# A change to a kernel

A Trainium2 kernel in raw Bass. Each change is traced through the code before it is run; then its result is given, and at the end why.

## The inputs

From the reference program:

~~~python
kernel_name = 'mk_perceiver_d2_seqx_r4_61d74f'
~~~

The reference program's inputs, by name, type and shape:

~~~text
x: float32 [1, 256, 1024]
ctx_4096: float32 [1, 4096, 1024]
mask_BxSxS2_ff0: float32 [1, 256, 4096]
L0_xattn_Wq: float32 [1536, 1024]
L0_xattn_Wk: float32 [384, 1024]
L0_xattn_Wv: float32 [384, 1024]
L0_xattn_Wo: float32 [1024, 1536]
L0_attn_wq: float32 [1024, 1024]
L0_attn_wk: float32 [256, 1024]
L0_attn_wv: float32 [256, 1024]
L0_attn_wo: float32 [1024, 1024]
L0_ffn_packed_weight: int32 [1024, 128]
L0_ffn_scale: float32 [1024, 8]
L0_ffn_bias: float32 [1024]
L1_xattn_wq: float32 [1024, 4096]
L1_xattn_wk: float32 [1024, 1024]
L1_xattn_wv: float32 [1024, 1024]
L1_xattn_wo: float32 [4096, 1024]
L1_attn_Lambda_ri: float32 [64, 2]
L1_attn_p_ri: float32 [64, 2]
L1_attn_q_ri: float32 [64, 2]
L1_attn_Vc_ri: float32 [64, 64, 2]
L1_attn_Ct_ri: float32 [1, 64, 2]
L1_attn_Bp: float32 [64, 1]
L1_attn_D: float32 [1]
L1_attn_log_step: float32 [1]
L1_ffn_gate_w: float32 [16, 1024]
L1_ffn_w_gate_up: float32 [16, 512, 1024]
L1_ffn_w_down: float32 [16, 1024, 256]
L1_ffn_shared_w_gate_up: float32 [2048, 1024]
L1_ffn_shared_w_down: float32 [1024, 1024]
~~~

## The kernel

This version passes the check below. Parts that the changes do not touch are left out, as marked.

~~~python
from contextlib import ExitStack
import concourse.bass as bass
import numpy as np
from concourse import mybir
F32 = mybir.dt.float32
F32R = mybir.dt.float32r
I32 = mybir.dt.int32
ALU = mybir.AluOpType
ACT = mybir.ActivationFunctionType
AX_X = mybir.AxisListType.X
P = 128
TOK = 256
TT = TOK // P
D = 1024
KC = D // P
CTX = 4096
CHUNK = 512
NCHUNK = CTX // CHUNK
GROUP = 2048
# ... lines 20 to 25 left out
EXPERTS, INTER = 16, 256
# ... lines 27 to 29 left out
NIBBLES = 8
QT0, KT0 = H0 * HD0 // P, KV0 * HD0 // P
G_Q0, G_WO0, G_QKV, G_WOA, G_Q1, G_WO1 = QT0 // 2, 2 * QT0 // 4, 3 * KC // 4, 2 * KC // 4, H1 // 2, 2 * H1 // 4
# ... lines 33 to 35 left out
        self.name, self.per, self.groups, self.start, self.base, self.latent = name, per, groups, start, base, latent
# ... lines 37 to 50 left out
class Attention:
    def __init__(self, name, heads, kv, hd, keys):
        self.name, self.H, self.KV, self.hd, self.S = name, heads, kv, hd, keys
        self.per = heads // kv
        self.chunks = [min(CHUNK, keys - c) for c in range(0, keys, CHUNK)]
# ... lines 56 to 67 stand in the diff
    A0 = Attention("a0", H0, KV0, HD0, S0)
    A1 = Attention("a1", H1, KV1, HD1, S1)
    P0 = Projection("p0", KT0 + 4, 3, 0, 0, KT0 + TT)
    PK = Projection("pk", KV1, 4, P0.end, P0.base + 3 + 2 * NCHUNK, 0)
    PV = Projection("pv", 8, 4, PK.end, PK.base + 4 + 2 * NCHUNK, 0)
    def dram(name, shape):
        return nc.dram_tensor(name, shape, F32, kind="Internal").ap()
# ... lines 75 to 87 left out
    with root:
        def sb(stack, name, shape, dt=F32):
            return stack.enter_context(nc.sbuf_tensor(name, shape, dt))
        sems = {}
        def sem(name):
            if name not in sems:
                sems[name] = root.enter_context(nc.semaphore(name))
            return sems[name]
        x_res = sb(root, "x_res", [P, TT, D])
        ident = sb(root, "ident", [P, P])
        zero = sb(root, "zero", [P, 512])
        stats = sb(root, "stats", [P, TT, 2, 6])
        mv = sb(root, "mean_var", [P, TT, 2])
        nrm = sb(root, "norm_steps", [P, 4, TT])
        with ExitStack() as s_x:
            xTh = sb(s_x, "xT_high", [P, KC, TOK], F32R)
            xTl = sb(s_x, "xT_low", [P, KC, TOK], F32R)
            stage = sb(s_x, "stage", [P, 2, GROUP])
# ... lines 106 to 139 left out
            with ExitStack() as s:
# ... lines 141 to 149 left out
                    qkv = sb(r, "qkv", [P, TT, 1536])
# ... lines 151 to 163 left out
                with ExitStack() as r:
                    packed = sb(r, "packed", [P, D], I32)
                    scale_b = sb(r, "scales", [P, D])
                    bias_b = sb(r, "bias", [P, D])
# ... lines 168 to 176 left out
                with ExitStack() as r:
# ... lines 178 to 183 left out
                    toep_l = sb(r, "toeplitz_low", [P, D], F32R)
# ... lines 185 to 190 stand in the diff
                    comb = sb(r, "combine", [P, TT, EXPERTS])
                    combT = sb(r, "combineT", [EXPERTS, TOK])
# ... lines 193 to 224 left out
        pb = root.enter_context(nc.psum_tensor("banks", [P, 8, 512], F32))
# ... lines 226 to 231 left out
        BASE, n = {}, PV.base + 4 + 2 * NCHUNK
# ... lines 233 to 235 left out
        USED, n = {}, 0
# ... lines 237 to 242 left out
        def load_group(sp, at, i, dst, src):
            if not (isinstance(i, int) and at + 2 * i < 2):
                sp.wait_ge(sem("group_low"), at + 2 * i - 1)
            sp.dma_start(dst, src).then_inc(half(at % 2), 16)
        def high_group(act, at, i, dst, src):
            act.wait_ge(half(at % 2), 16 * (at // 2 + i + 1))
            act.activation(dst, src, ACT.Copy).then_inc(sem("group_high"), 1)
        def low_group(dve, at, i, dst, src, high):
# ... lines 251 to 257 stand in the diff
            weights_used(act, name, i, s)
            at, i = (BASE[name] + s, i) if at is None else (at, 0)
            high_group(act, at, i, wh[:, s], stage[:, at % 2])
        def low_weights(dve, name, i, s, at=None):
            at, i = (BASE[name] + s, i) if at is None else (at, 0)
            low_group(dve, at, i, wl[:, s], stage[:, at % 2], wh[:, s])
# ... lines 264 to 273 left out
        def stage_half(at):
            return stage[:, at % 2]
# ... lines 276 to 304 left out
        def item_before(p, i, r, part=None):
            if part == "latent":
                n, per = p.first(NCHUNK - 2) + p.per + r, p.per
# ... lines 308 to 315 left out
            return p.first(i) - p.per + last_in(p.per, r)
        def last_in(per, slot):
# ... lines 318 to 325 stand in the diff
                if p is PK:
                    if isinstance(i, int) and i == 0:
                        sp.wait_ge(sem("xT_banks"), 4)
                    if not isinstance(i, int) or i >= 2:
                        sp.wait_ge(sem("prj_out"), PK.first(i - 1))
                    sp.dma_start(rope_t[:, s], t["rope_k"][i]).then_inc(sem(f"table_loaded{s}"), 16)
# ... lines 332 to 334 left out
            def other_chunks(p):
                chunk(p, 1, 1)
                with sp.Fori(1, NCHUNK // 2) as j:
                    for s in range(2):
                        chunk(p, 2 * j + s, s)
            def stream(name, pairs, start=0):
                with sp.Fori(start, pairs) as i:
                    for s in range(2):
                        load_group(sp, BASE[name] + s, i, stage[:, (BASE[name] + s) % 2], t["w_" + name][2 * i + s])
# ... lines 344 to 350 stand in the diff
                        if kind == "q":
# ... lines 352 to 369 left out
            def output_weights(name, a, tiles_d):
                order, w = output_order(a)
                for n, (kind, g) in enumerate(order):
# ... lines 373 to 376 left out
                    else:
                        load_group(sp, at, 0, stage[:, at % 2], t["w_" + name][g])
# ... lines 379 to 384 stand in the diff
                sp.dma_start(dst[:], t[name]).then_inc(sem("s4_loaded"), 16)
            sp.dma_start(s_step[:, 0:1], t["log_step"].partition_broadcast(P)).then_inc(sem("s4_loaded"), 16)
            for n in range(2):
# ... lines 388 to 392 left out
                if n == 0:
                    sp.wait_ge(sem("zeroed"), 1)
                    sp.dma_start(kern_d[0:P].unsqueeze(0), zero[0:1, 0:P]).then_inc(sem("s4_zeros_out"), 16)
# ... lines 396 to 399 left out
            for p in (PK, PV):
                chunk(p, 0, 0)
                for g in range(p.groups):
                    matrix_in(p, g)
                other_chunks(p)
            for s in range(2):
                load_group(sp, BASE["q0"] + s, 0, stage[:, (BASE["q0"] + s) % 2], t["w_q0"][s])
            phase(sp, 1)
            stream("q0", G_Q0 // 2, 1)
            phase(sp, 2)
            for s in range(4):
# ... lines 411 to 413 left out
            attention(A0, q0_heads, k0_heads, v0_d)
            phase(sp, 3)
            heads_stored(A0)
            output_weights("wo0", A0, o0_tiles)
            sp.wait_ge(sem("wo0_added"), 2)
            sp.dma_start(sa_cs[:], t["rope_self"]).then_inc(sem("self_tables"), 16)
            sp.dma_start(causal[:], t["causal"]).then_inc(sem("self_tables"), 16)
            stream("qkv", G_QKV // 2)
            stream("woa", G_WOA // 2)
            sp.wait_ge(sem("xT_low"), 4 * 3)
            sp.dma_start(packed[:], t["packed"]).then_inc(sem("ffn_loaded"), 16)
            for g in range(D // P):
                n = P // NIBBLES
                sp.dma_start(scale_b[n * g:n * g + n, :], t["scaleT"][g].partition_broadcast(n)).then_inc(sem("ffn_loaded"), 16)
            sp.dma_start(bias_b[:], t["bias"].partition_broadcast(P)).then_inc(sem("ffn_loaded"), 16)
            sp.wait_ge(sem("ffn_added"), 2)
            sp.dma_start(q1_t[:], t["rope_q"]).then_inc(sem("q1_table_loaded"), 16)
            stream("q1", G_Q1 // 2)
            phase(sp, 4)
            for s in range(2):
                sp.wait_ge(sem(f"q1_stored{s}"), 16 * (G_Q1 // 2))
            attention(A1, q1_d, k1_d, v1_d)
# ... lines 436 to 446 left out
            for k in range(TT):
                sp.wait_ge(sem("out_ready"), k + 1)
                sp.dma_start(out.rearrange("o (a p) d -> p (o a) d", p=P)[:, k], x_res[:, k]).then_inc(sem("out_stored"), 16)
            sp.wait_ge(sem("out_stored"), 16 * TT)
        @block.gpsimd
        def _(pool):
            pool.memset(zero[:], 0.0).then_inc(sem("zeroed"), 1)
# ... lines 454 to 464 left out
            def p0_item(i, r):
                src = prj_o[:, r % 4]
                if r < KT0:
                    return k0_d[r, :, bass.ds(i * CHUNK, CHUNK)], src
                return v0_v[:, :, bass.ds(i * 4 + r - KT0, 1), :].rearrange("p k t d -> p (k t) d"), \
                    src[:, 0:KV0 * HD0].rearrange("p (k d) -> p k d", k=KV0)
# ... lines 471 to 503 left out
            def attention(a):
                b = abuf[a.name]
                last_k, last_v = a.NC, a.NH
# ... lines 507 to 513 stand in the diff
                        if first and m == 0:
                            pool.wait_ge(sem(a.name + "_item_split"), n)
# ... lines 516 to 535 left out
                        pool.wait_ge(sem(a.name + "_item_high"), g * a.N + n + 1)
                        pool.tensor_tensor(low, src, high, ALU.subtract).then_inc(sem(a.name + "_item_split"), 1)
# ... lines 538 to 547 left out
            attention(A1)
# ... lines 549 to 555 stand in the diff
                for j in range(4):
                    act.wait_ge(sem("xT_banks"), 4 * n + j + 1)
                    act.activation(xTh[:, 2 * j:2 * j + 2, :], pb[:, bank + j, :].rearrange("p (k n) -> p k n", k=2),
                                   ACT.Copy).then_inc(sem("xT_high"), 1)
            def split(p, i, s):
                if isinstance(i, int) and i < 2:
                    before = {"p0": None, "pk": P0, "pv": PK}[p.name]
                    if before:
                        act.wait_ge(sem("prj_item"), used(before, NCHUNK - 2 + i))
# ... lines 565 to 572 left out
            def prj_copy(p, i, r, width, part=None):
                n = p.first(NCHUNK - 1) - p.latent + r if part else p.first(i) + r
                before = slot_before(p, i, r, part)
# ... lines 576 to 591 left out
            def chunk(p, i, items=None):
                for r in items or range(p.per):
                    item(p, i, r)
# ... lines 595 to 599 left out
            def stream(name, pairs):
                with act.Fori(1, pairs) as i:
                    for s in range(2):
                        high_weights(act, name, i, s)
# ... lines 604 to 612 left out
            def attention(a, o_d):
                b = abuf[a.name]
                halves = [w // TOK for w in a.chunks]
# ... lines 616 to 631 left out
                def row_copy(v, j):
# ... lines 633 to 635 left out
                    act.activation(b["bc"][0:a.hd, :], pb[0:a.hd, 6 + j % 2, TOK:2 * TOK], ACT.Copy)\
                        .then_inc(sem(a.name + "_row_copied"), 1)
# ... lines 638 to 644 stand in the diff
                def head(v, j, first=False):
# ... lines 646 to 656 left out
                with act.Fori(1, a.KV) as g:
                    for j in range(4):
# ... lines 659 to 670 stand in the diff
# ... lines 671 to 697 left out
            def q0_item(i, s, first=False):
                act.wait_ge(sem("weights_used"), USED["q0"] + 2 * i + s + 1)
# ... lines 700 to 715 left out
# ... lines 716 to 722 stand in the diff
                for k in range(TT):
                    ins = act.activation(qkv[:, k, 512 * n:512 * n + 512], pb[:, 4 + 2 * (n % 2) + k, :], ACT.Copy)
                ins.then_inc(sem("qkv_out"), 1)
            def queries_copy(n):
                for b in (2 * n, 2 * n + 1):
                    act.wait_ge(sem("sq_banks"), b + 1)
                    act.activation(sqT[:, 2 * b:2 * b + 2, :], pb[:, b, :].rearrange("p (k n) -> p k n", k=2),
# ... lines 730 to 742 stand in the diff
# ... lines 743 to 756 left out
            for g in range(KVA):
# ... lines 758 to 760 left out
                act.activation(spT[:, g % 2, 0], pb[:, 3, :], ACT.Copy)
                act.activation(spT[:, g % 2, 1], pb[:, 4, :], ACT.Copy).then_inc(sem("self_pT_a"), 1)
# ... lines 763 to 785 stand in the diff
            with act.Fori(1, G_Q1 // 2 - 1) as i:
# ... lines 787 to 794 left out
# ... lines 795 to 813 stand in the diff
                    if not (isinstance(x, int) and x == 0):
                        act.wait_ge(sem("silu_used"), 2 * x + k - 1)
                    act.activation(sg[:, k], pb[:, 4 + 2 * par + k, 0:TOK], ACT.Sigmoid).then_inc(sem("sigmoid"), 1)
                for k in range(2):
                    act.wait_ge(sem("activated"), 2 * x + k + 1)
                    act.activation(ach[:, par, k], acf[:, k], ACT.Copy).then_inc(sem("activated_high"), 1)
# ... lines 820 to 833 left out
        def _(dve):
            done = [0]
            def link(ins):
# ... lines 837 to 848 stand in the diff
                link(dve.reciprocal(nrm[:, 1, :], nrm[:, 1, :]))
                link(dve.tensor_tensor(nrm[:, 2, :], nrm[:, 1, :], nrm[:, 1, :], ALU.mult))
                link(dve.tensor_tensor(nrm[:, 2, :], nrm[:, 2, :], nrm[:, 0, :], ALU.mult))
                link(dve.tensor_scalar(nrm[:, 2, :], nrm[:, 2, :], -0.5, 1.5, ALU.mult, ALU.add))
                link(dve.tensor_tensor(nrm[:, 2, :], nrm[:, 2, :], nrm[:, 1, :], ALU.mult))
                for k in range(TT):
# ... lines 855 to 863 stand in the diff
                    dve.tensor_tensor(xTl[:, 2 * j:2 * j + 2, :], pb[:, bank + j, :].rearrange("p (k n) -> p k n", k=2),
                                      xTh[:, 2 * j:2 * j + 2, :], ALU.subtract).then_inc(sem("xT_low"), 1)
# ... lines 866 to 871 left out
            def rope(m, before, out, src, table, cosine, swapped, dst, stored):
                dve.wait_ge(sem("swapped"), m + 1)
                if not (isinstance(before, int) and before == 0):
                    dve.wait_ge(sem(out), before)
# ... lines 876 to 880 left out
                dve.tensor_tensor(dst, cosine, swapped, ALU.add).then_inc(sem(out), 1)
# ... lines 882 to 887 left out
            def output_weights(name, a, high, low):
                order, w = output_order(a)
# ... lines 890 to 897 left out
            def add_product(name, halves, groups):
                for n in range(halves):
                    dve.wait_ge(sem("weights_used"), USED[name] + groups // halves * (n + 1))
                    for k in range(TT):
# ... lines 902 to 908 stand in the diff
# ... lines 909 to 935 left out
                def recip(v, j):
                    p = j % 2
                    dve.wait_ge(sem(a.name + "_exp"), v * a.NC + a.NC)
                    dve.tensor_reduce(b["rs"][:, p], b["sm"][:, p], AX_X, ALU.add).then_inc(sem(a.name + "_recip"), 1)
# ... lines 940 to 951 left out
                def head(v, g, j, first=False, last=False):
                    for c in range(a.NC):
# ... lines 954 to 956 left out
                        if c == 1 and not first:
                            before = 2 * g + (j - 1) // 2
# ... lines 959 to 976 stand in the diff
# ... lines 977 to 1025 left out
            def s4_roots():
# ... lines 1027 to 1075 left out
                link(dve.tensor_tensor(s_g[:, 2], s_g[:, 2], s_g[:, 3], ALU.add))
# ... lines 1077 to 1088 stand in the diff
            xT_low(0, bank=4)
# ... lines 1090 to 1116 left out
            with dve.Fori(1, G_Q0 // 2) as i:
                for s in range(2):
                    low_weights(dve, "q0", i, s)
            phase(dve, 2)
# ... lines 1121 to 1128 stand in the diff
                lo, heads = 16 * n, 16 if n < 2 else KVA
# ... lines 1130 to 1142 left out
                    link(ins)
# ... lines 1144 to 1155 stand in the diff
                for j in range(2, GA):
# ... lines 1157 to 1198 left out
            self_normalise(KVA - 1)
# ... lines 1200 to 1213 stand in the diff
                                       ALU.arith_shift_right))
# ... lines 1215 to 1236 stand in the diff
            with dve.Fori(1, G_Q1 // 2 - 1) as i:
# ... lines 1238 to 1248 left out
            dve.wait_ge(sem("gate_high"), 1)
# ... lines 1250 to 1270 stand in the diff
                return ap.unsqueeze(2).broadcast_to([P, TT, EXPERTS])
# ... lines 1272 to 1288 left out
            link(dve.tensor_tensor(lg[:, 6], lg[:, 6], wide(lm[:, 5]), ALU.mult))
# ... lines 1290 to 1303 stand in the diff
                    n = 2 * x + k
# ... lines 1305 to 1332 left out
            dve.wait_ge(sem("weights_used"), USED["moe"] + G_MOE)
# ... lines 1334 to 1338 left out
        def _(pe):
            def product(dst, wh_, wl_, xh_, xl_, start, stop):
                pe.matmul(dst, wh_, xh_, start=start, stop=False)
                pe.matmul(dst, wh_, xl_, start=False, stop=False)
                return pe.matmul(dst, wl_, xh_, start=False, stop=stop)
# ... lines 1344 to 1353 left out
            def weights_ready(name, i, s):
                pe.wait_ge(sem("group_low"), BASE[name] + 2 * i + s + 1)
            def bank_free(p, i, r, part=None):
                before = item_before(p, i, r, part)
                if before is not None:
                    pe.wait_ge(sem("prj_out"), before + 1)
# ... lines 1360 to 1365 stand in the diff
                                      c == 0, c == KC - 1)
                    else:
                        at = P * (r - KT0)
                        ins = values0(r, x[0][:, at:at + P], x[1][:, at:at + P], c)
                ins.then_inc(sem("prj_item"), 1)
# ... lines 1371 to 1399 left out
            def chunk_ready(p, i, s):
                at, n = context_groups(p, i, s)[1]
                pe.wait_ge(sem("group_low"), at + 2 * n + 1)
            def chunk(p, item, i, s):
                chunk_ready(p, i, s)
                for r in range(p.per):
                    item(i, s, r)
# ... lines 1407 to 1417 left out
                                pe.wait_ge(sem("xT_low"), 4 * turned + c // 2 + 1)
                            ins = product(pb[0:rows, 4 + s, TOK * h:TOK * h + TOK], w[0][:, c, h, 0:rows],
                                          w[1][:, c, h, 0:rows], xTh[:, c], xTl[:, c], c == 0, c == KC - 1)
                    ins.then_inc(sem("weights_used"), 1)
# ... lines 1422 to 1426 left out
            def rows_times(name, halves, tiles, high, low, rows, order, after=None, turned=None):
                n = 0
                for c in range(halves):
                    for t0 in range(0, tiles, 4):
# ... lines 1431 to 1437 left out
                        for m in range(4):
                            if turned is not None and c == 0 and m % 2 == 0:
                                pe.wait_ge(sem("xT_low"), 4 * turned + (t0 + m) // 2 + 1)
# ... lines 1441 to 1445 left out
                        ins.then_inc(sem("weights_used"), 1)
# ... lines 1447 to 1449 left out
            def attention(a):
                b = abuf[a.name]
                halves = [w // TOK for w in a.chunks]
                def scores(v, g, j, c):
# ... lines 1454 to 1462 stand in the diff
                        q = [b[x][:, j, P * k:P * k + P] for x in ("qh", "ql")]
# ... lines 1464 to 1476 left out
                def values(v, g, j, c):
# ... lines 1478 to 1484 stand in the diff
                        for i in range(2):
# ... lines 1486 to 1512 left out
                for j in range(4):
# ... lines 1514 to 1537 stand in the diff
            with pe.Fori(1, NCHUNK // 2 - 1) as j:
# ... lines 1539 to 1627 left out
            for n in range(NIBBLES):
                pe.wait_ge(sem("xT_low"), 4 * 3 + n // 2 + 1)
                pe.wait_ge(sem("ffn_low"), n + 1)
                for k in range(TT):
                    for c in range(2):
# ... lines 1633 to 1639 stand in the diff
            attention(A1)
# ... lines 1641 to 1648 left out
            for k in range(TT):
                for c in range(2):
                    tiles = 4 * c + 4
                    for m in range(tiles):
                        lo = max(512 * c, P * m)
                        if k == 0 and m % 2 == 0:
                            pe.wait_ge(sem("xT_low"), 4 * 5 + m // 2 + 1)
# ... lines 1656 to 1662 stand in the diff
                for c in range(KC):
                    if k == 0 and c % 2 == 0:
# ... lines 1665 to 1675 stand in the diff
# ... lines 1676 to 1680 left out
# ... lines 1681 to 1696 stand in the diff
                pe.wait_ge(sem("activated_low"), 2 * x + 2)
                for m in range(2):
                    for k in range(TT):
                        for c in range(2):
                            a = [y[:, par, m, P * k:P * k + P] for y in (ach, acl)]
# ... lines 1702 to 1709 stand in the diff
# ... lines 1710 to 1763 left out
    a["w_q0"] = two_tiles(i["L0_xattn_Wq"].T)
# ... lines 1765 to 1792 left out
    order = [gu[0, 0], gu[0, 1]]
# ... lines 1794 to 1810 left out
~~~

## The check

Each version is built for the chip and then run in the instruction-level simulator with its race detector on. The run must end, and the outputs must be finite and agree with the reference within bounds. A version can fail by a data race, a semaphore race, a deadlock, NaN or inf, wrong values, a read of memory that it has not written, or a refusal by the build. The simulator fills memory that was never written with NaN and refuses most reads of bytes that still belong to an earlier tile.

## Change 1, to the kernel above

~~~diff
--- before.py
+++ after.py
@@ -56,12 +56,15 @@
         self.NC = len(self.chunks)
         self.NH = keys // (2 * P)
         self.NI = -(-keys // 1024)
-        self.items = [("q", j) for j in range(self.per - 1)] + [("k", m) for m in range(self.NI)]
-        self.items += [("q", self.per - 1)] + [("v", m) for m in range(self.NI)]
+        q, k, v = ([(x, j) for j in range(n)] for x, n in (("q", self.per), ("k", self.NI), ("v", self.NI)))
+        self.items = q[:-1] + k + q[-1:] + v
+        self.first_items = q[:1] + k + q[1:] + v
         self.N = len(self.items)
         assert self.per == 4 and self.N % 2 == 0
-    def at(self, kind, m):
-        return self.items.index((kind, m))
+    def order(self, g):
+        return self.first_items if isinstance(g, int) and g == 0 else self.items
+    def at(self, kind, m, g):
+        return self.order(g).index((kind, m))
     def keys_of(self, m):
         return min(1024, self.S - 1024 * m)
 def build(nc, t, out):
@@ -185,6 +188,7 @@
                     gw = sb(r, "gate_w", [P, P])
                     gwh = sb(r, "gate_w_high", [P, P], F32R)
                     gwl = sb(r, "gate_w_low", [P, P], F32R)
+                    zero_r = sb(r, "zero_rounded", [P, 512], F32R)
                     iota = sb(r, "expert_index", [P, TT, EXPERTS])
                     lg = sb(r, "router", [P, 8, TT, EXPERTS])
                     lm = sb(r, "router_scalars", [P, 8, TT])
@@ -251,7 +255,7 @@
             dve.wait_ge(sem("group_high"), at + 2 * i + 1)
             dve.tensor_tensor(dst, src, high, ALU.subtract).then_inc(sem("group_low"), 1)
         def weights_used(e, name, i, s):
-            before = USED[name] + (2 * i + s - 1 if not (isinstance(i, int) and i == 0) else 0)
+            before = USED[name] + 2 * i + s - 1
             if not (isinstance(before, int) and before <= 0):
                 e.wait_ge(sem("weights_used"), before)
         def high_weights(act, name, i, s, at=None):
@@ -318,8 +322,6 @@
             return max(range(slot, per, 4))
         @block.sync
         def _(sp):
-            sp.dma_start(x_res[:], t["x"].rearrange("o (a p) d -> p (o a) d", p=P)).then_inc(sem("x_loaded"), 16)
-            sp.dma_start(ident[:], t["ident"]).then_inc(sem("ident_loaded"), 16)
             def chunk(p, i, s):
                 for g, (at, n) in enumerate(context_groups(p, i, s)):
                     load_group(sp, at, n, stage_half(at), t["ctxT"][i, g])
@@ -344,7 +346,7 @@
             def attention(a, q_d, k_d, v_d):
                 b = abuf[a.name]
                 def group(g):
-                    for n, (kind, m) in enumerate(a.items):
+                    for n, (kind, m) in enumerate(a.order(g)):
                         s = n % 2
                         if not (isinstance(g, int) and g == 0 and n < 2):
                             sp.wait_ge(sem(a.name + "_item_split"), g * a.N + n - 1)
@@ -379,6 +381,8 @@
             for g, (at, _) in enumerate(context_groups(P0, 0, 0)):
                 load_group(sp, at, 0, stage_half(at), t["ctxT"][0, g])
                 matrix_in(P0, g)
+            sp.dma_start(x_res[:], t["x"].rearrange("o (a p) d -> p (o a) d", p=P)).then_inc(sem("x_loaded"), 16)
+            sp.dma_start(ident[:], t["ident"]).then_inc(sem("ident_loaded"), 16)
             matrix_in(P0, 2)
             for dst, name in ((s_lam, "lam"), (s_vec, "s4_vec"), (s_vct, "vct"), (s_bp, "bp"), (s_cs, "co_si"),
                               (s_w, "twiddle"), (s_f, "dft")):
@@ -507,7 +511,7 @@
                 count = [len(a.items[s::2]) for s in range(2)]
                 def group(g):
                     first = isinstance(g, int) and g == 0
-                    for n, (kind, m) in enumerate(a.items):
+                    for n, (kind, m) in enumerate(a.order(g)):
                         s = n % 2
                         if first and kind != "v":
                             continue
@@ -549,7 +553,7 @@
             phase(pool, 5)
         @block.scalar
         def _(act):
-            def sqrt_and_halves(n):
+            def deviation(n):
                 act.wait_ge(sem("variance"), n)
                 act.activation(nrm[:, 1, :], nrm[:, 0, :], ACT.Sqrt).then_inc(sem("deviation"), 1)
             def xT_high(n, bank=0):
@@ -638,7 +642,7 @@
                 def store(v, j):
                     act.wait_ge(sem(a.name + "_normed"), v + 1)
                     act.dma_start(o_d[v], b["ot"][0:a.hd, j % 2]).then_inc(sem(f"{a.name}_o_stored{j % 2}"), 16)
-                for n, (kind, m) in enumerate(a.items[0:a.at("v", 0)]):
+                for n, (kind, m) in enumerate(a.first_items[0:a.at("v", 0, 0)]):
                     act.wait_ge(sem(f"{a.name}_item_loaded{n % 2}"), 16 * (n // 2 + 1))
                     high, _, src = first_item(a, kind, m, n % 2)
                     act.activation(high, src, ACT.Copy).then_inc(sem(a.name + "_item_high"), 1)
@@ -659,12 +663,12 @@
                         head(4 * g + j, j)
                 row_copy(a.H - 1, 1)
                 store(a.H - 1, 1)
-            sqrt_and_halves(1)
             groups = context_groups(P0, 0, 0)
             high_group(act, groups[0][0], 0, context(ctx_h, 0, 0, 0), stage_half(groups[0][0]))
             matrix_high(P0, 0)
             high_group(act, groups[1][0], 0, context(ctx_h, 0, 0, 1), stage_half(groups[1][0]))
             matrix_high(P0, 1)
+            deviation(1)
             matrix_high(P0, 2)
             split(P0, 1, 1)
             xT_high(0, bank=4)
@@ -716,7 +720,9 @@
             attention(A0, o0_d)
             phase(act, 3)
             output_weights("wo0", A0, a0h)
-            sqrt_and_halves(2)
+            high_weights(act, "qkv", 0, 0)
+            deviation(2)
+            high_weights(act, "qkv", 0, 1)
             xT_high(1)
             def qkv_copy(n):
                 act.wait_ge(sem("weights_used"), USED["qkv"] + 2 * (n + 1))
@@ -730,13 +736,16 @@
                                    ACT.Copy).then_inc(sem("sqT"), 1)
             for n in range(3):
                 for s in range(2):
-                    high_weights(act, "qkv", n, s)
+                    if n > 0:
+                        high_weights(act, "qkv", n, s)
                 if n >= 1:
                     qkv_copy(n - 1)
                 if n == 2:
                     queries_copy(0)
             qkv_copy(2)
             queries_copy(1)
+            for s in range(2):
+                high_weights(act, "woa", 0, s)
             act.wait_ge(sem("self_keys_zeroed"), 1)
             for b in range(4):
                 act.wait_ge(sem("sk_turned"), b + 1)
@@ -763,23 +772,26 @@
                 if g + 1 < KVA:
                     self_exps(g + 1)
             xT_high(2)
-            for i in range(2):
-                for s in range(2):
-                    high_weights(act, "woa", i, s)
-            sqrt_and_halves(3)
-            xT_high(3)
-            for n in range(NIBBLES):
+            def nibble_high(n):
                 act.wait_ge(sem("dequantised"), n + 1)
                 if n >= 2:
                     act.wait_ge(sem("ffn_used"), n - 1)
                 act.activation(fh[:, n % 2], wd[:, n % 2], ACT.Copy).then_inc(sem("ffn_high"), 1)
-            sqrt_and_halves(4)
+            for s in range(2):
+                high_weights(act, "woa", 1, s)
+            for n in range(2):
+                nibble_high(n)
+            high_weights(act, "q1", 0, 0)
+            deviation(3)
+            high_weights(act, "q1", 0, 1)
+            xT_high(3)
+            for n in range(2, NIBBLES):
+                nibble_high(n)
+            deviation(4)
             xT_high(4)
             def q1_item(i, s, first=False):
                 swap_halves(("weights_used", USED["q1"] + 2 * i + s + 1), None if first else ("q1_out", 2 * i + s - 1),
                             pb[:, 4 + s, :], q1_s[:, s])
-            for s in range(2):
-                high_weights(act, "q1", 0, s)
             for s in range(2):
                 high_weights(act, "q1", 1, s)
                 q1_item(0, s, first=True)
@@ -795,19 +807,20 @@
             act.wait_ge(sem("s4_toeplitz"), 1)
             act.activation(toep_h[:].rearrange("p (a n) -> p a n", a=2), pb[:, 0:2, :], ACT.Copy).then_inc(sem("toep_high"), 1)
             act.wait_ge(sem("router_loaded"), 48)
+            act.activation(zero_r[:], zero[:], ACT.Copy)
             act.activation(gwh[:], gw[:], ACT.Copy).then_inc(sem("gate_high"), 1)
             output_weights("wo1", A1, a1h)
-            sqrt_and_halves(5)
+            deviation(5)
             xT_high(5)
-            sqrt_and_halves(6)
+            for s in range(2):
+                high_weights(act, "moe", 0, s)
+            deviation(6)
             xT_high(6)
             act.wait_ge(sem("logits_max"), 1)
             for k in range(TT):
                 ins = act.activation(lg[:, 1, k], lg[:, 0, k], ACT.Exp, bias=lm[:, 0, k:k + 1],
                                      accum_out=lm[:, 1, k:k + 1])
             ins.then_inc(sem("router_exp"), 1)
-            for s in range(2):
-                high_weights(act, "moe", 0, s)
             def activate(x, par):
                 for k in range(2):
                     act.wait_ge(sem("weights_used"), USED["moe"] + (k + 1 if isinstance(x, int) and x == 0 else 3 * x + k))
@@ -837,12 +850,12 @@
                 done[0] += 1
                 ins.then_inc(sem("dve_chain"), 1)
                 dve.wait_ge(sem("dve_chain"), done[0])
+            def half_stats(k, c):
+                return dve.bn_stats(stats[:, k, c], x_res[:, k, 512 * c:512 * c + 512])
             def norm_stats(n):
                 for k in range(TT):
-                    for c in range(2):
-                        ins = dve.bn_stats(stats[:, k, c], x_res[:, k, 512 * c:512 * c + 512])
-                    link(ins)
-                    link(dve.bn_aggr(mv[:, k], stats[:, k]))
+                    ins = dve.bn_aggr(mv[:, k], stats[:, k])
+                link(ins)
                 dve.tensor_scalar(nrm[:, 0, :], mv[:, :, 1], EPS, None, ALU.add).then_inc(sem("variance"), 1)
             def norm_rows(n, rows):
                 dve.wait_ge(sem("deviation"), n)
@@ -855,9 +868,6 @@
                     ins = dve.tensor_scalar(rows[:, k], x_res[:, k], mv[:, k, 0:1], nrm[:, 2, k:k + 1],
                                             ALU.subtract, ALU.mult)
                 ins.then_inc(sem("rows_ready"), 1)
-            def layernorm(n):
-                norm_stats(n)
-                norm_rows(n, xn)
             def xT_low(n, bank=0):
                 for j in range(4):
                     dve.wait_ge(sem("xT_high"), 4 * n + j + 1)
@@ -902,7 +912,10 @@
                         cols = x_res[:, k, 512 * n:512 * n + 512]
                         ins = dve.tensor_tensor(cols, cols, pb[:, 4 + 2 * (n % 2) + k, :], ALU.add)
                     ins.then_inc(sem(name + "_added"), 1)
-                dve.wait_ge(sem(name + "_added"), halves)
+                    dve.wait_ge(sem(name + "_added"), n + 1)
+                    for k in range(TT):
+                        ins = half_stats(k, n)
+                link(ins)
             def attention(a):
                 b = abuf[a.name]
                 halves = [w // TOK for w in a.chunks]
@@ -959,18 +972,17 @@
                             normalise(v - 1, j + 1, None if isinstance(before, int) and before <= 0 else before)
                     recip(v, j)
                 def item_low(n):
-                    kind, m = a.items[n]
+                    kind, m = a.first_items[n]
                     high, low, src = first_item(a, kind, m, n % 2)
                     dve.wait_ge(sem(a.name + "_item_high"), n + 1)
                     dve.tensor_tensor(low, src, high, ALU.subtract).then_inc(sem(a.name + "_item_split"), 1)
-                ready = a.at("k", 0) + 2
-                for n in range(ready):
-                    item_low(n)
+                ready = 0
                 for c in range(a.NC):
                     if c % 2 == 0:
-                        for n in range(ready, min(ready + 1, a.at("v", 0))):
+                        more = min(ready + {0: 4, 2: 2, 4: 2}.get(c, 1), a.at("v", 0, 0))
+                        for n in range(ready, more):
                             item_low(n)
-                        ready += 1
+                        ready = more
                     evac(0, 0, c)
                 dve.wait_ge(sem("ident_loaded"), 16)
                 for j in range(4):
@@ -1077,12 +1089,16 @@
                 dve.tensor_reduce(s_gr[:, 0], s_g[:, 0], AX_X, ALU.add)
                 link(dve.tensor_reduce(s_gr[:, 1], s_g[:, 2], AX_X, ALU.add))
                 dve.sem_inc(sem("s4_half"), 1)
-            dve.wait_ge(sem("x_loaded"), 16)
-            norm_stats(1)
             groups = context_groups(P0, 0, 0)
             for g, (at, _) in enumerate(groups):
                 low_group(dve, at, 0, context(ctx_l, 0, 0, g), stage_half(at), context(ctx_h, 0, 0, g))
                 matrix_low(P0, g)
+            dve.wait_ge(sem("x_loaded"), 16)
+            for k in range(TT):
+                for c in range(2):
+                    ins = half_stats(k, c)
+            link(ins)
+            norm_stats(1)
             matrix_low(P0, 2)
             norm_rows(1, xn1)
             split(P0, 1, 1)
@@ -1121,8 +1137,11 @@
             attention(A0)
             phase(dve, 3)
             output_weights("wo0", A0, a0h, a0l)
+            low_weights(dve, "qkv", 0, 0)
             add_product("wo0", 2, G_WO0)
-            layernorm(2)
+            norm_stats(2)
+            norm_rows(2, xn)
+            low_weights(dve, "qkv", 0, 1)
             xT_low(1)
             def self_rope(n):
                 dve.wait_ge(sem("qkv_out"), n + 1)
@@ -1144,12 +1163,15 @@
                 dve.sem_inc(sem("self_rows"), 1)
             for i in range(G_QKV // 2):
                 for s in range(2):
-                    low_weights(dve, "qkv", i, s)
+                    if i > 0:
+                        low_weights(dve, "qkv", i, s)
                 if i == 0:
                     dve.wait_ge(sem("self_tables"), 32)
                 else:
                     self_rope(i - 1)
             self_rope(2)
+            for s in range(2):
+                low_weights(dve, "woa", 0, s)
             dve.wait_ge(sem("self_keys_zeroed"), 1)
             for b in range(4):
                 dve.wait_ge(sem("sk_turned"), b + 1)
@@ -1200,14 +1222,7 @@
             dve.wait_ge(sem("self_out"), KVA)
             dve.sem_inc(sem("rows_ready"), 1)
             xT_low(2)
-            for i in range(2):
-                for s in range(2):
-                    low_weights(dve, "woa", i, s)
-            add_product("woa", 2, G_WOA)
-            layernorm(3)
-            xT_low(3)
-            dve.wait_ge(sem("ffn_loaded"), 16 * 10)
-            for n in range(NIBBLES):
+            def nibble_low(n):
                 if n >= 2:
                     dve.wait_ge(sem("ffn_low"), n - 1)
                 link(dve.tensor_scalar(nib[:, n % 2], packed[:], 4 * n, 28, ALU.logical_shift_left,
@@ -1215,22 +1230,39 @@
                 dve.tensor_tensor(wd[:, n % 2], nib[:, n % 2], scale_b[:], ALU.mult).then_inc(sem("dequantised"), 1)
                 dve.wait_ge(sem("ffn_high"), n + 1)
                 dve.tensor_tensor(fl[:, n % 2], wd[:, n % 2], fh[:, n % 2], ALU.subtract).then_inc(sem("ffn_low"), 1)
-            dve.wait_ge(sem("ffn_used"), NIBBLES)
+            for s in range(2):
+                low_weights(dve, "woa", 1, s)
+            dve.wait_ge(sem("ffn_loaded"), 16 * 10)
+            for n in range(2):
+                nibble_low(n)
+            low_weights(dve, "q1", 0, 0)
+            add_product("woa", 2, G_WOA)
+            norm_stats(3)
+            norm_rows(3, xn)
+            low_weights(dve, "q1", 0, 1)
+            xT_low(3)
+            for n in range(2, NIBBLES):
+                nibble_low(n)
             for k in range(TT):
-                link(dve.tensor_tensor(x_res[:, k], x_res[:, k], bias_b[:], ALU.add))
+                ins = dve.tensor_tensor(x_res[:, k], x_res[:, k], bias_b[:], ALU.add)
+            link(ins)
+            for k in range(TT):
+                dve.wait_ge(sem("ffn_used"), NIBBLES + k)
                 link(dve.tensor_tensor(x_res[:, k].rearrange("p (a n) -> p a n", a=2),
                                        x_res[:, k].rearrange("p (a n) -> p a n", a=2),
                                        pb[:, 4 + 2 * k:6 + 2 * k, :], ALU.add))
                 dve.sem_inc(sem("ffn_added"), 1)
-            layernorm(4)
+                for c in range(2):
+                    ins = half_stats(k, c)
+            link(ins)
+            norm_stats(4)
+            norm_rows(4, xn)
             xT_low(4)
             dve.wait_ge(sem("q1_table_loaded"), 16)
             def q1_rope(i, s, first=False):
                 n = 2 * i + s
                 rope(PK.per * NCHUNK + n, n, "q1_out", pb[:, 4 + s, :], q1_t, q1_c[:], q1_s[:, s], q1_o[:, s],
                      None if first else (f"q1_stored{s}", 16 * i))
-            for s in range(2):
-                low_weights(dve, "q1", 0, s)
             for s in range(2):
                 low_weights(dve, "q1", 1, s)
                 q1_rope(0, s, first=True)
@@ -1250,21 +1282,28 @@
             dve.tensor_tensor(gwl[:], gw[:], gwh[:], ALU.subtract).then_inc(sem("gate_low"), 1)
             output_weights("wo1", A1, a1h, a1l)
             add_product("wo1", 2, G_WO1)
-            layernorm(5)
+            norm_stats(5)
+            norm_rows(5, xn)
             xT_low(5)
+            for s in range(2):
+                low_weights(dve, "moe", 0, s)
             dve.wait_ge(sem("s4_D_loaded"), 16)
             for k in range(TT):
                 link(dve.scalar_tensor_tensor(x_res[:, k], xn[:, k], s_d[:, 0:1], x_res[:, k], ALU.mult, ALU.add))
-            dve.wait_ge(sem("s4_item"), 1)
             for k in range(TT):
+                dve.wait_ge(sem("s4_item"), k + 1)
                 link(dve.tensor_tensor(x_res[:, k].rearrange("p (a n) -> p a n", a=2),
                                        x_res[:, k].rearrange("p (a n) -> p a n", a=2),
                                        pb[:, 2 * k:2 * k + 2, :], ALU.add))
                 dve.sem_inc(sem("s4_added"), 1)
-            layernorm(6)
+                for c in range(2):
+                    ins = half_stats(k, c)
+            link(ins)
+            norm_stats(6)
+            norm_rows(6, xn)
             xT_low(6)
             dve.wait_ge(sem("logits"), 1)
-            link(dve.tensor_copy(lg[:, 0], pb[:, 4, 0:TT * EXPERTS].rearrange("p (k n) -> p k n", k=TT)))
+            link(dve.tensor_copy(lg[:, 0], pb[:, 6, 0:TT * EXPERTS].rearrange("p (k n) -> p k n", k=TT)))
             dve.tensor_reduce(lm[:, 0], lg[:, 0], AX_X, ALU.max, negate=True).then_inc(sem("logits_max"), 1)
             dve.wait_ge(sem("router_exp"), 1)
             def wide(ap):
@@ -1290,14 +1329,12 @@
             dve.tensor_tensor(comb[:], lg[:, 4], lg[:, 6], ALU.add).then_inc(sem("combine"), 1)
             dve.memset(combB[:, EXPERTS:], 1.0)
             dve.wait_ge(sem("combine_turned"), 1)
-            dve.tensor_copy(combT[:], pb[0:EXPERTS, 4, 0:TOK]).then_inc(sem("combineT"), 1)
+            dve.tensor_copy(combT[:], pb[0:EXPERTS, 7, 0:TOK]).then_inc(sem("combineT"), 1)
             for n in range(EXPERTS // 2):
                 dve.wait_ge(sem("combine_rows"), n + 1)
                 dve.tensor_copy(combB[:, 2 * n:2 * n + 2, :], pb[:, n % 4, :].rearrange("p (a n) -> p a n", a=2))\
                     .then_inc(sem("combine_copied"), 1)
             dve.wait_ge(sem("combine_copied"), EXPERTS // 2)
-            for s in range(2):
-                low_weights(dve, "moe", 0, s)
             def activate(x, par):
                 first = isinstance(x, int) and x == 0
                 for k in range(2):
@@ -1360,6 +1397,8 @@
             def p0_item(i, s, r):
                 bank_free(P0, i, r)
                 for c in range(KC):
+                    if isinstance(i, int) and i == r == 0 and c == KC // 2:
+                        chunk_ready(P0, 0, 0)
                     x = [y[:, s, c] for y in (ctx_h, ctx_l)]
                     if r < KT0:
                         ins = product(pb[:, r % 4, :], res_h[:, 2 + r, c], res_l[:, 2 + r, c], x[0], x[1],
@@ -1454,9 +1493,9 @@
                     first = isinstance(v, int) and v == 0
                     s, w, at = (j * a.NC + c) % 2, a.chunks[c], CHUNK * c
                     if c == 0:
-                        pe.wait_ge(sem(a.name + "_item_split"), g * a.N + a.at("q", j) + 1)
+                        pe.wait_ge(sem(a.name + "_item_split"), g * a.N + a.at("q", j, g) + 1)
                     if j == 0 and c % 2 == 0:
-                        pe.wait_ge(sem(a.name + "_item_split"), g * a.N + a.at("k", c // 2) + 1)
+                        pe.wait_ge(sem(a.name + "_item_split"), g * a.N + a.at("k", c // 2, g) + 1)
                     if not (first and c < 2):
                         pe.wait_ge(sem(a.name + "_evacuated"), v * a.NC + c - 1)
                     for k in range(TT):
@@ -1478,7 +1517,7 @@
                     for m in range(2 * c, 2 * c + halves[c]):
                         s = (j * a.NH + m) % 2
                         if j == 0 and m % 4 == 0:
-                            pe.wait_ge(sem(a.name + "_item_split"), g * a.N + a.at("v", m // 4) + 1)
+                            pe.wait_ge(sem(a.name + "_item_split"), g * a.N + a.at("v", m // 4, g) + 1)
                         if m == 0 and not (isinstance(v, int) and v < 2):
                             pe.wait_ge(sem(a.name + "_normed"), v - 1)
                         pe.wait_ge(sem(a.name + "_pT_low"), v * a.NH + m + 1)
@@ -1514,24 +1553,27 @@
                     head(a.H - 4 + j, a.KV - 1, j, last=(j == 3))
                 values(a.H - 1, a.KV - 1, 3, a.NC - 1)
                 row(a.H - 1, 1)
-            pe.wait_ge(sem("ident_loaded"), 16)
-            chunk_ready(P0, 0, 0)
             for r in range(P0.per):
                 matrix_ready(P0, r // 2 if r < KT0 else 2)
                 p0_item(0, 0, r)
                 if r == 3:
+                    pe.wait_ge(sem("ident_loaded"), 16)
                     turn_rows(0, src=xn1, bank=4)
             pe.wait_ge(sem("xT_low"), 4)
             pe.wait_ge(sem("s4_loaded"), 16 * 8)
             for n in range(2):
                 ins = pe.matmul(pb[:, 4, n:n + 1], s_vct[:, n], s_bp[:], start=True, stop=True)
             ins.then_inc(sem("s4_B"), 1)
+            chunk_ready(P0, 1, 1)
+            for r in range(KT0):
+                p0_item(1, 1, r)
             pe.wait_ge(sem("s4_fractions"), 1)
             for c in range(KC):
                 ins = pe.matmul(pb[:, 5, 8 * c:8 * c + 8], s_num[:, c // 4, P * (c % 4):P * (c % 4) + P],
                                 s_v8[:].rearrange("p a b -> p (a b)"), start=True, stop=True)
             ins.then_inc(sem("s4_sums"), 1)
-            chunk(P0, p0_item, 1, 1)
+            for r in range(KT0, P0.per):
+                p0_item(1, 1, r)
             pe.wait_ge(sem("s4_half"), 1)
             pe.matmul(pb[:, 6, 0:8], s_f[:, 0], s_gr[:, 0], start=True, stop=False)
             pe.matmul(pb[:, 6, 0:8], s_f[:, 1], s_gr[:, 1], start=False, stop=True).then_inc(sem("s4_time"), 1)
@@ -1633,7 +1675,8 @@
                         x = [y[:, n, P * k:P * k + P] for y in (xTh, xTl)]
                         w = [y[:, n % 2, 512 * c:512 * c + 512] for y in (fh, fl)]
                         ins = product(pb[:, 4 + 2 * k + c, :], x[0], x[1], w[0], w[1], n == 0, n == NIBBLES - 1)
-                ins.then_inc(sem("ffn_used"), 1)
+                    if k == 1 or n == NIBBLES - 1:
+                        ins.then_inc(sem("ffn_used"), 1)
             turn_rows(4)
             heads_of("q1", G_Q1, HD1, "q1_out", turned=4)
             phase(pe, 4)
@@ -1656,7 +1699,7 @@
                         w = [y[:, lo - P * m:512 * c + 512 - P * m] for y in (toep_h, toep_l)]
                         x = [y[:, m, P * k:P * k + P] for y in (xTh, xTl)]
                         ins = product(pb[:, 2 * k + c, lo - 512 * c:512], x[0], x[1], w[0], w[1], m == 0, m == tiles - 1)
-            ins.then_inc(sem("s4_item"), 1)
+                ins.then_inc(sem("s4_item"), 1)
             turn_rows(6)
             pe.wait_ge(sem("gate_low"), 1)
             for k in range(TT):
@@ -1665,11 +1708,22 @@
                         pe.wait_ge(sem("xT_low"), 4 * 6 + c // 2 + 1)
                     x = [y[:, c, P * k:P * k + P] for y in (xTh, xTl)]
                     w = [y[:, EXPERTS * c:EXPERTS * c + EXPERTS] for y in (gwh, gwl)]
-                    ins = product(pb[:, 4, EXPERTS * k:EXPERTS * k + EXPERTS], x[0], x[1], w[0], w[1], c == 0, c == KC - 1)
+                    ins = product(pb[:, 6, EXPERTS * k:EXPERTS * k + EXPERTS], x[0], x[1], w[0], w[1], c == 0, c == KC - 1)
             ins.then_inc(sem("logits"), 1)
+            def gate_up(x, par, pair, first, k):
+                s = first % 2
+                weights_ready("moe", pair + first // 2, s)
+                w = [y[:, s].rearrange("p (c u n) -> p c u n", c=KC, u=2) for y in (wh, wl)]
+                for u in range(2):
+                    for c in range(KC):
+                        ins = product(pb[:, 4 + 2 * par + k, TOK * u:TOK * u + TOK], w[0][:, c, u], w[1][:, c, u],
+                                      xTh[:, c], xTl[:, c], c == 0, c == KC - 1)
+                ins.then_inc(sem("weights_used"), 1)
+            for k in range(2):
+                gate_up(0, 0, 0, k, k)
             pe.wait_ge(sem("combine"), 1)
             for k in range(TT):
-                ins = pe.transpose(pb[0:EXPERTS, 4, P * k:P * k + P], comb[:, k], ident[:])
+                ins = pe.transpose(pb[0:EXPERTS, 7, P * k:P * k + P], comb[:, k], ident[:])
             ins.then_inc(sem("combine_turned"), 1)
             pe.wait_ge(sem("combineT"), 1)
             for n in range(EXPERTS // 2):
@@ -1681,16 +1735,7 @@
             pe.wait_ge(sem("combine_copied"), EXPERTS // 2)
             pe.wait_ge(sem("zeroed"), 1)
             for n in range(4):
-                pe.matmul(pb[:, n, :], zero[:, 0:P], zero[:], start=True, stop=False)
-            def gate_up(x, par, pair, first, k):
-                s = first % 2
-                weights_ready("moe", pair + first // 2, s)
-                w = [y[:, s].rearrange("p (c u n) -> p c u n", c=KC, u=2) for y in (wh, wl)]
-                for u in range(2):
-                    for c in range(KC):
-                        ins = product(pb[:, 4 + 2 * par + k, TOK * u:TOK * u + TOK], w[0][:, c, u], w[1][:, c, u],
-                                      xTh[:, c], xTl[:, c], c == 0, c == KC - 1)
-                ins.then_inc(sem("weights_used"), 1)
+                pe.matmul(pb[:, n, :], zero_r[:, 0:P], zero_r[:], start=True, stop=False)
             def down(x, par, pair, first, last=False):
                 s = first % 2
                 weights_ready("moe", pair + first // 2, s)
@@ -1702,8 +1747,6 @@
                             w = [y[:, s, D * m + 512 * c:D * m + 512 * c + 512] for y in (wh, wl)]
                             ins = product(pb[:, 2 * k + c, :], a[0], a[1], w[0], w[1], False, last and m == 1)
                 ins.then_inc(sem("weights_used"), 1)
-            for k in range(2):
-                gate_up(0, 0, 0, k, k)
             with pe.Fori(0, ALL_EXPERTS // 2 - 1) as j:
                 for q in range(2):
                     x, pair = 2 * j + q + 1, 3 * j + 1
~~~

### Trace

1. The diff, hunk by hunk.
 - `Attention`: `first_items` and `order(g)` give group 0 its own item order; `at` takes `g`.
 - New SBUF buffer `zero_r`, [P, 512] F32R.
 - `weights_used`: the threshold for i = 0 becomes USED + s - 1.
 - SP: the `x_res` and `ident` loads move behind the first two P0 matrix groups; `group` walks `a.order(g)`. Pool does the same.
 - ACT: `sqrt_and_halves` becomes `deviation`. High halves of qkv (0,0), (0,1), woa (0), q1 (0) and moe (0) move earlier. Nibbles 0 and 1 come before `deviation(3)`. `zero_r` is written.
 - DVE: `half_stats` runs inside `add_product`. Low halves move earlier to match ACT. `item_low` is spread over `c`. `ffn_added` and `s4_added` go per row tile. Logits move to bank 6 and the turned combine to bank 7.
 - PE: `chunk_ready` moves inside `p0_item`; chunk (1,1) is split around `s4_sums`; `ffn_used` and `s4_item` gain one count; the first `gate_up` moves up; the zeroing matmul uses `zero_r`.

2. First items. With 4096 keys, NI = 4 and NC = 8. `first_items` is q0, k0..k3, q1, q2, q3, v0..v3, so `a.at("v", 0, 0)` = 8 in both orders. On DVE, `ready` goes to 4 at c = 0, 6 at c = 2, 8 at c = 4, and stays at 8. Scores for c need k at index 1 + c//2, a split count of 2 + c//2: 2 at c = 0 and 5 at c = 6. The counts 4, 6 and 8 stay ahead, and all eight are split before the j loop. ACT makes the same eight highs in the same order through `a.first_items[0:a.at("v", 0, 0)]`. S0 and S1 themselves are left out; 4096 rests on P0, PK and PV walking CTX. No stall appears here on that reading.

3. Start of the program. SP loads context group 0, matrix 0, context group 1, matrix 1, then `x_res`, then matrix 2. ACT converts the first four, then `deviation(1)`, then matrix 2. DVE splits the same four, waits for `x_loaded`, signals `variance`, then `matrix_low(P0, 2)`. ACT's `deviation(1)` needs only `variance` 1, which DVE reaches without matrix 2. Could SP block ahead of `x_res`? Its earlier loads wait for `group_low` of groups that DVE splits before `x_loaded`. This is acyclic.
 PE's first product has c < 4 before `chunk_ready(P0, 0, 0)`. Matrix 0 follows context group 0 in the group order, so `matrix_ready(P0, 0)` already covers the first half of the context. For c from 4 on, `chunk_ready` covers the rest.

4. `weights_used` threshold. Item USED + s of a stream overwrites slot s, whose previous user is item USED + s - 2 in the global count, complete when the count reaches USED + s - 1. The new threshold is that number as long as each USED is even; the lines filling USED are left out. The relaxation is tight but enough.

5. ACT and DVE now take qkv's first group early. Which load feeds it, and when is that load issued? The SP queue in phase 3 reads, unchanged by any hunk:
 `output_weights("wo0", A0, o0_tiles)`
 `sp.wait_ge(sem("wo0_added"), 2)`
 two table loads
 `stream("qkv", G_QKV // 2)`
 `stream` has `start=0`, so its first trip, i = 0, s = 0, issues the load of `t["w_qkv"][0]`. That is after `wo0_added` ≥ 2. The hunk offsets agree that nothing in this stretch changed: +2 enters the hunk at line 379, the two added lines make +4, and the next hunk starts at 507 → 511.

6. Who raises `wo0_added`? Only `add_product`, on DVE: `ins.then_inc(sem(name + "_added"), 1)`, once per half, two halves. DVE now reads:
 `output_weights("wo0", A0, a0h, a0l)`
 `low_weights(dve, "qkv", 0, 0)`
 `add_product("wo0", 2, G_WO0)`
 `low_weights` calls `low_group`, which starts with `dve.wait_ge(sem("group_high"), at + 2 * i + 1)`, here BASE["qkv"] + 1.

7. Who raises `group_high` to BASE["qkv"] + 1? ACT does, in `high_weights(act, "qkv", 0, 0)`, through `high_group`: `act.wait_ge(half(at % 2), 16 * (at // 2 + i + 1))`. With at = BASE["qkv"], that is 16 · (BASE["qkv"]//2 + 1). Could earlier loads meet this count? Each `load_group` adds 16 to the half of its own parity, and the group with number `at` brings that half to 16 · (at//2 + 1). The loads of wo0 and before have smaller numbers and leave the half at 16 · (BASE["qkv"]//2). The missing 16 can only come from qkv's load 0. The lines that fill BASE are left out, but a count met early would let ACT read an unfilled stage half, which contradicts the purpose of `at`.

8. The circle closes. SP waits for `wo0_added` 2 before loading qkv 0. DVE will not reach the first `wo0_added` increment until `low_group` passes. `low_group` waits for ACT, and ACT waits for SP's load. The four waits are on in-order queues, and none of them is conditional on data or timing. Is there another qkv load? The printed SP body preloads only q0 (`load_group(sp, BASE["q0"] + s, 0, ...)` before phase 1, followed by `stream("q0", G_Q0 // 2, 1)`). qkv has no such preload, and its stream starts at 0. The hang is certain on every schedule.

9. The same shape recurs for q1. SP has `sp.wait_ge(sem("ffn_added"), 2)` before `stream("q1", ...)`. ACT now does `high_weights(act, "q1", 0, 0)` ahead of nibbles 2 to 7, and DVE does `low_weights(dve, "q1", 0, 0)` ahead of `add_product("woa", ...)`. `ffn_added` needs `ffn_used` ≥ 8, which needs nibble 7. That is a second cycle, met later.
 woa also runs early, but its `stream("woa", ...)` follows qkv's stream with no wait between, so it is not part of either cycle.

10. Remaining places, briefly. `ffn_used`: the last nibble increments for k = 0 and k = 1, so it reaches 8 then 9, and DVE waits for `NIBBLES + k`, 8 then 9. `s4_item` gives 1 and 2, matching `k + 1`. `zero_r` is written by ACT before `gate_high`; DVE's `gate_low` follows that, and PE waits for `gate_low` before the zeroing matmul, so its bytes are ordered. Logits in bank 6 and turned combine in bank 7 stay clear of the early `gate_up`, which uses banks 4 and 5 for par 0.
 `half_stats` on `x_res` follows its `_added` wait, and `norm_stats` follows `link`.

11. Splitting PE chunk (1,1) around `s4_sums` depends on ACT's order of copies, which is left out, so it is not decided here.

12. Weighing. Nothing printed shows a race or a bad value before phase 3. The qkv cycle in steps 5 to 8 is met first and is independent of schedule; the q1 cycle stands behind it. The forecast is a hang, with SP at `wo0_added`, ACT at a stage half, and DVE at `group_high`.

Verdict before the run: it deadlocks (chance of passing: 4 in 100).

### Result

The version deadlocked.

~~~text
DeadlockException: Deadlock detected!
simulate(): machine quiescent with 52 timeline(s) still parked — deadlock:
  core 0 I-15287: parked on SemWait { wait: SyncWait { sync_type: semaphore, id: 205, ant_name: Some("rows_ready"), wait_mode: sem_ge_imm, wait_value: Some(2), wait_reg: None }, receive_overhead_ns: 29 }
  core 0 I-207
~~~

## Trying a fix

Steps 5 to 8 found this hang, and step 9 its q1 twin. The parked wait, `rows_ready` at least 2, fits PE awaiting `norm_rows(2, xn)`, which DVE cannot reach behind `low_weights(dve, "qkv", 0, 0)`. The second timeline, `I-207`, is cut off. SP must load both first pairs earlier.

~~~diff
--- before.py
+++ after.py
@@ -420,8 +420,10 @@
             heads_stored(A0)
             output_weights("wo0", A0, o0_tiles)
+            for s in range(2):
+                load_group(sp, BASE["qkv"] + s, 0, stage[:, (BASE["qkv"] + s) % 2], t["w_qkv"][s])
             sp.wait_ge(sem("wo0_added"), 2)
             sp.dma_start(sa_cs[:], t["rope_self"]).then_inc(sem("self_tables"), 16)
             sp.dma_start(causal[:], t["causal"]).then_inc(sem("self_tables"), 16)
-            stream("qkv", G_QKV // 2)
+            stream("qkv", G_QKV // 2, 1)
             stream("woa", G_WOA // 2)
             sp.wait_ge(sem("xT_low"), 4 * 3)
@@ -431,7 +433,9 @@
                 sp.dma_start(scale_b[n * g:n * g + n, :], t["scaleT"][g].partition_broadcast(n)).then_inc(sem("ffn_loaded"), 16)
             sp.dma_start(bias_b[:], t["bias"].partition_broadcast(P)).then_inc(sem("ffn_loaded"), 16)
+            for s in range(2):
+                load_group(sp, BASE["q1"] + s, 0, stage[:, (BASE["q1"] + s) % 2], t["w_q1"][s])
             sp.wait_ge(sem("ffn_added"), 2)
             sp.dma_start(q1_t[:], t["rope_q"]).then_inc(sem("q1_table_loaded"), 16)
-            stream("q1", G_Q1 // 2)
+            stream("q1", G_Q1 // 2, 1)
             phase(sp, 4)
             for s in range(2):
~~~

Each first pair now waits for `group_low` counts of earlier groups, and q1's also behind `xT_low` 12, all of which DVE reaches before its early split, so both cycles open. The streams start at 1, so every group is loaded once and the half counts stay the same. The tables keep their waits, and no space is added. The remaining risk is the early moe pair, whose SP load is in left-out lines, and races after phase 3 that the hang hid. Chance of passing: 85 in 100.

The patched version passed the check.

The run confirms that issuing both first pairs ahead of their waits cures the hang in the simulator; the patched version was not run on a chip. It orders nothing more than needed: the early splits, the table waits and the rest of the change stay. The q1 hunk was never tested alone. That PE held the parked wait rests on left-out lines, as does the moe pair's load, which needed no change here.

## Why change 1 failed

The deciding rule is in the code: on an in-order queue, no wait may depend on a load issued behind it. Before the change, qkv's splits stood after `add_product("wo0", 2, G_WO0)` and `layernorm(2)`, and q1's after `layernorm(4)`, so SP's order was harmless. The Trainium skill's hang page lists an unsatisfiable set of semaphore waits as a usual cause, so a chip would hang too (not run).

The trace in hindsight. The forecast was right, and by the real cause: steps 5 to 8 decided it.

Step 8 miscounts: "The four waits are on in-order queues". The ring has three waits: SP on `wo0_added`, DVE on `group_high`, ACT on the stage half.

Step 1 says that `ffn_added` and `s4_added` "go per row tile". Their increments already stood inside the loop over `k`. What the change makes per row tile is the wait on `ffn_used` and on `s4_item`.

Step 10 says that `half_stats` follows "its `_added` wait". That holds only in `add_product`. At the start it follows the `x_loaded` wait, and in the `ffn_added` and `s4_added` loops it follows the chain wait in `link`. The verdict rests on neither point.

Step 9's second ring, q1, is opened in the patched version as well. That it would hang by itself was not run.

Steps 2, 4, 7 and 11 leaned on left-out lines: S0 and S1, USED, BASE and ACT's copies. Step 2's ground for 4096 also passes over a printed line: `P0 = Projection("p0", KT0 + 4, 3, 0, 0, KT0 + TT)` appears to give P0 a latent part, so A0 may have more keys than CTX, and NI = 4, NC = 8 and the index 8 may be too low for it; the verdict does not rest on them. The patched version keeps the PE split of step 11 and passed, which settles that doubt for the simulator only.

To carry over. When a weight conversion is moved ahead of a step on the compute engines, find where the loading queue issues that load, and check that no wait before it needs the step just overtaken.
